# A change to a kernel

A Trainium2 kernel in raw Bass. Each change is traced through the code before it is run; then its result is given, and at the end why.

## The inputs

From the reference program:

~~~python
kernel_name = 'mk_xattn_ffn_d1_seqx_r4_7d4b97'
~~~

The reference program's inputs, by name, type and shape:

~~~text
x: float32 [4, 1024, 256]
ctx_1024: float32 [4, 77, 256]
mask_BxS2_bk0: bool [4, 77]
L0_xattn_Wq: float32 [256, 256]
L0_xattn_bq: float32 [256]
L0_xattn_Wk: float32 [256, 256]
L0_xattn_bk: float32 [256]
L0_xattn_Wv: float32 [256, 256]
L0_xattn_bv: float32 [256]
L0_xattn_Wo: float32 [256, 256]
L0_xattn_bo: float32 [256]
L0_ffn_Wr: float32 [256, 8]
L0_ffn_W1: float32 [8, 256, 1024]
L0_ffn_W2: float32 [8, 1024, 256]
~~~

## The kernel

This version passes the check below. Parts that the changes do not touch are left out, as marked.

~~~python
from contextlib import ExitStack
import numpy as np
import concourse.bass as bass
from concourse import mybir
from concourse.alu_op_type import AluOpType as ALU
F32 = mybir.dt.float32
BF16 = mybir.dt.bfloat16
I32 = mybir.dt.int32
U8 = mybir.dt.uint8
ACT = mybir.ActivationFunctionType
AX = mybir.AxisListType
P = 128
B, S, D = 4, 1024, 256
H = 16
DH = D // H
SK = 77
E, FF = 8, 1024
TOK = B * S
CAP = int(1.25 * TOK / E)
KD = D // P
HH = H // KD
TPG = 4
GT = TPG * P
NG = TOK // GT
GPB = S // GT
FC = FF // P
SC = CAP // P
MIN_TILES = 2
ROW = D + 4
MEAN, RSTD, GATE, TOKEN = D, D + 1, D + 2, D + 3
EPS = 1e-5
MASKED = -3.0e38
FAR = 65536.0
QUARTER = 32
HALF = 64
ROUNDS = 4
PIECES = 3
def wait(eng, sem, value):
    if value <= 0:
        return
    eng.wait_ge(sem, value)
def pipeline(step):
    def at(g):
        return g if 0 <= g < NG else None
    for g in range(-2, NG + 2):
        step(at(g + 2), at(g + 1), at(g), at(g - 1), at(g - 2))
def has(g):
    return g is not None
def next_expert(n):
    return n + 1 if n + 1 < E else None
def skipped_too(c, tiles):
    return 1 if c < tiles - 1 else SC - tiles + 1
def xattn_moe(nc, x, ctxT, mask, wqT, bq, wkT, bk, wvT, bv, woT, bo, wr, w1, w2, out):
    ctx = ExitStack()
    with ctx:
        def sb(name, shape, dt=F32):
            return ctx.enter_context(nc.sbuf_tensor(name, shape, dt))
        def sem(name):
            return ctx.enter_context(nc.semaphore(name))
        slots_dram = nc.dram_tensor("slot_rows", (E * CAP, ROW), F32, kind="Internal").ap()
        ident = sb("ident", [P, P])
        ident16 = sb("ident16", [P, P], BF16)
        before = sb("before", [P, P], BF16)
        ones = sb("ones", [P, P], BF16)
# ... lines 65 to 76 left out
        wr_sb = sb("wr_sb", [P, KD, E])
# ... lines 78 to 99 left out
        sums = sb("sums", [HALF, P])
        rsum = sb("rsum", [HALF, P])
        rows = [sb(f"rows{i}", [P, TPG, ROW]) for i in range(2)]
        t_sb = sb("t_sb", [P, TPG, D])
        tT = sb("tT", [P, KD, GT])
# ... lines 105 to 111 left out
        lgT = sb("lgT", [E, GT])
# ... lines 113 to 117 left out
        onehot = sb("onehot", [P, TPG, E], BF16)
        taken = sb("taken", [P, E], BF16)
        group_taken = sb("group_taken", [P, E])
        posm = sb("posm", [P, TPG, E])
# ... lines 122 to 131 left out
        attnU = shared[:, 2 * 4 * GT:].rearrange("p (r n) -> p r n", r=ROUNDS)
# ... lines 133 to 139 left out
        attnC = [attn_mem[:, i, :, :] for i in range(2)]
        recip = attn_mem[:, 2, :, :]
# ... lines 142 to 149 left out
        tps = ctx.enter_context(nc.psum_tensor("tps", [P, 4, 512], F32))
        nat = ctx.enter_context(nc.psum_tensor("nat", [P, 2, 512], F32))
        wk = [ctx.enter_context(nc.psum_tensor(f"wk{i}", [P, 512], F32)) for i in range(2)]
# ... lines 153 to 156 left out
        wq_loaded = sem("wq_loaded")
        w_attn_loaded = sem("w_attn_loaded")
        x_loaded = [sem(f"x_loaded{g}") for g in range(NG)]
        moved = [sem(f"moved{r}") for r in range(ROUNDS)]
        recip_spread = sem("recip_spread")
        slots_zeroed = sem("slots_zeroed")
        rows_free = sem("rows_free")
# ... lines 164 to 173 left out
        mask_ready = sem("mask_ready")
# ... lines 175 to 188 left out
        q_ready = sem("q_ready")
# ... lines 190 to 198 left out
        attnU_ready = sem("attnU_ready")
        rsum_ready = sem("rsum_ready")
        attn_ready = sem("attn_ready")
        proj_ps = sem("proj_ps")
        x1_ready = sem("x1_ready")
# ... lines 204 to 208 left out
        tT_ready = sem("tT_ready")
        lgT_ps = sem("lgT_ps")
        lgT_ready = sem("lgT_ready")
# ... lines 212 to 218 left out
        posm_ready = sem("posm_ready")
# ... lines 220 to 240 left out
        WQ_LOADS = 2
        ATTN_W_LOADS = 6
        K_LOADS = 3
        V_LOADS = 2
        MASK_LOADS = 1 + B
        MOVES = 16 * 5
        SPREADS = 16 * KD * TPG
        def group(g, j=0, n=TPG):
            return slice(TPG * g + j, TPG * g + j + n)
        def used_tiles(eng, n):
            return eng.value_load(tiles_used[0:1, n:n + 1], min_val=MIN_TILES, max_val=SC)
# ... lines 252 to 258 left out
        def _(sp):
            def load_x(g):
                sp.dma_start(x_sb[:, group(g), :], x_tiles[:, group(g), :]).then_inc(x_loaded[g], 16)
            sp.sem_inc(base_stored, 16)
            load_x(0)
            sp.dma_start(wq_sb[:, :, :], wqT.rearrange("(k p) n -> p k n", p=P)).then_inc(wq_loaded, 16)
            sp.dma_start(bq_sb[:, :], bq[:, :]).then_inc(wq_loaded, 16)
            load_x(1)
            for m in range(KD):
                for par in range(2):
                    sp.dma_start(wo_sb[par * HALF:(par + 1) * HALF, m, :], wo_parts[m, par]).then_inc(w_attn_loaded, 16)
            sp.dma_start(bo_sb[:, :], bo.rearrange("(a n) -> a n", a=1).broadcast_to([P, D])).then_inc(w_attn_loaded, 16)
            sp.dma_start(wr_sb[:, :, :], wr.rearrange("(k p) e -> p k e", p=P)).then_inc(w_attn_loaded, 16)
            for g in range(2, NG):
                load_x(g)
            sp.wait_ge(consts_set, 1)
            sp.dma_start(slots_dram.rearrange("(p s) r -> p s r", p=P),
                         zeros[:, None, :].broadcast_to([P, E * CAP // P, ROW])).then_inc(slots_zeroed, 16)
            def load_weights(n):
                sp.dma_start(w1_sb[n % 2][:, :, :], w1[n].rearrange("(k p) f -> p k f", p=P)).then_inc(w_loaded[n % 2], 16)
                sp.dma_start(w2_sb[n % 2][:, :, :], w2[n].rearrange("(c p) d -> p c d", p=P)).then_inc(w_loaded[n % 2], 16)
            def move(g, r):
                m, par = r // 2, r % 2
                wait(sp, attnU_ready, ROUNDS * g + r + 1)
                at = m * 32 + par * 16
                sp.dma_start(sums[at:at + 16, :], attnU[DH:P:QUARTER, r, :].rearrange("p (t n) -> p t n", t=TPG)
                             ).then_inc(moved[r], 16)
                wait(sp, proj_ps, 2 * (g - 1))
                for q in range(4):
                    to = par * HALF + q * DH
                    sp.dma_start(attnC[g % 2][to:to + DH, m, :], attnU[q * QUARTER:q * QUARTER + DH, r, :]).then_inc(moved[r], 16)
            def spread(g):
                wait(sp, rsum_ready, g + 1)
                wait(sp, attn_ready, KD * g)
                for m in range(KD):
                    for t in range(TPG):
                        sp.dma_start(recip[:, m, t * P:(t + 1) * P],
                                     rsum[m * 32 + t:m * 32 + 32:TPG, None, :].broadcast_to([HH, DH, P])
                                     ).then_inc(recip_spread, 16)
            def store_base(g):
                wait(sp, base_ready, g + 2)
                sp.dma_start(out_tiles[:, group(g), :], base[:, :, :]).then_inc(base_stored, 16)
            def load_slots(n):
                wait(sp, y_ready, SC * (n - 1))
                sp.dma_start(srow[n % 2], slots_dram[n * CAP:(n + 1) * CAP, :].rearrange("(s p) r -> p s r", p=P)
                             ).then_inc(srow_loaded[n % 2], 16)
            def step(a, n, c, r, o):
                if has(r):
                    move(r, 3)
                    spread(r)
                if c == 1:
                    load_weights(0)
                if c == 2:
                    load_weights(1)
                if has(o) and o > 0:
                    store_base(o - 1)
                if has(c):
                    for k in range(3):
                        move(c, k)
            pipeline(step)
            for par in range(2):
                sp.wait_ge(rows_sent[par], 16 * TOK // P // 2)
            for n in range(2):
                load_slots(n)
            store_base(NG - 1)
            for n in range(2, E):
                load_slots(n)
                load_weights(n)
            sp.wait_ge(base_stored, 16 * (NG + 1))
        @block.gpsimd
        def _(pool):
# ... lines 330 to 393 left out
            def free_rows(g):
                wait(pool, rows_sent[g % 2], 16 * TPG * (g // 2 + 1))
                pool.sem_inc(rows_free, 1)
# ... lines 397 to 447 left out
        def _(act):
# ... lines 449 to 456 left out
            def copy_xnT(g):
                for k in range(KD):
                    wait(act, xnT_ps, KD * g + k + 1)
                    act.copy(xnT[:, k, :], wk[k][:, :]).then_inc(xnT_ready, 1)
            def bias_query(g, m):
                wait(act, wq_loaded, 16 * WQ_LOADS)
                wait(act, q_ps, KD * g + m + 1)
                act.activation(qT[g % 2][:, m, :], wk[1][:, :], ACT.Identity, bias=bq_sb[:, m:m + 1]).then_inc(q_ready, 1)
            def copy_maxT(g):
                wait(act, maxT_ps, g + 1)
                act.copy(maxT[:, :], nat[:, 0, :]).then_inc(maxT_ready, 1)
            def exponentials(g, r):
                for i in range(2):
                    wait(act, scoresT_ps, 2 * (ROUNDS * g + r) + i + 1)
                    act.activation(probsT[0:SK, r % 2, 2 * i:2 * i + 2, :], tps[0:SK, 2 * i:2 * i + 2, :], ACT.Exp,
                                   bias=mask_key[:, g // GPB:g // GPB + 1]).then_inc(probsT_ready, 1)
            def copy_attn(g, r):
                wait(act, attn_ps, ROUNDS * g + r + 1)
                wait(act, moved[r], MOVES * g)
                act.copy(attnU[:, r, :], wk[1 if r < 2 else 0][:, :]).then_inc(attnU_ready, 1)
            def copy_tT(g):
                for k in range(KD):
                    wait(act, tT_ps, KD * g + k + 1)
                    act.copy(tT[:, k, :], wk[1 - k][:, :]).then_inc(tT_ready, 1)
            def step(a, n, c, r, o):
                if has(c):
                    copy_maxT(c)
                if has(o):
                    copy_tT(o)
                if c == 0:
                    act.wait_ge(mask_ready, 3)
                if has(c):
                    exponentials(c, 0)
                if has(n):
                    bias_query(n, 1)
                if has(o):
                    wait(act, lgT_ps, o + 1)
                    act.copy(lgT[:, :], wk[0][0:E, :]).then_inc(lgT_ready, 1)
                if has(c):
                    copy_attn(c, 0)
                    exponentials(c, 1)
                if has(o):
                    wait(act, lsh_ready, o + 1)
                    act.activation(lexp[:, :, :], lsh[:, :, :], ACT.Exp).then_inc(lexp_ready, 1)
                if has(c):
                    copy_attn(c, 1)
                    exponentials(c, 2)
                if has(a):
                    copy_xnT(a)
                if has(c):
                    copy_attn(c, 2)
                    exponentials(c, 3)
                if has(a):
                    bias_query(a, 0)
                if has(c):
                    copy_attn(c, 3)
            pipeline(step)
            def copy_tT_slots(n):
                for k in range(KD):
                    wait(act, tT_slots_ps, 3 * n + k + 1)
                    act.copy(tT_slots[n % 2][:, k, 0:4 * P], nat[:, k, :]).then_inc(tT_slots_ready, 1)
                wait(act, tT_slots_ps, 3 * n + 3)
                act.copy(tT_slots[n % 2][:, :, 4 * P:5 * P],
                         tps[:, 2, 0:KD * P].rearrange("p (k s) -> p k s", k=KD)).then_inc(tT_slots_ready, 1)
            def rectify_pair(n, i, tiles=None):
                wait(act, hidden_ps[0], SC * n + i + 1)
                act.activation(hidden[:, 4 * i:4 * i + 2, :], tps[:, 2 * i, :].rearrange("p (f s) -> p f s", f=2),
                               ACT.Relu).then_inc(hidden_ready[0], skipped_too(i, tiles) if tiles else 1)
            def rectify_low(n, c, tiles):
                wait(act, hidden_ps[0], SC * n + c + 1)
# ... lines 527 to 542 left out
        def _(dve):
# ... lines 544 to 559 left out
            def scale_keys():
                for m in range(KD):
                    dve.wait_ge(kT_ps, m + 1)
                    dve.tensor_scalar(kT[:, m, :], wk[m][:, 0:B * SK], bk_sb[:, m:m + 1], float(DH) ** -0.5,
                                      ALU.add, ALU.mult).then_inc(kT_ready, 1)
# ... lines 565 to 587 left out
            def row_maxima(g, k):
                j, m = k // KD, k % KD
                wait(dve, nat_ps, 2 * TPG * g + k + 1)
                if k == 0:
                    wait(dve, pieces_ready, g)
                dve.tensor_reduce(rowmax[:, j, :, m, :], nat_heads, AX.X, ALU.max).then_inc(rowmax_ready, 1)
            def split_maxima(g):
                flat = rowmax[:, :, :, :, :].rearrange("p t g m r -> p (t g) (m r)")
                rest = rest1[:, :, :, :, :].rearrange("p t g m r -> p (t g) (m r)")
                parts = max_nat[:, :, :].rearrange("p t (g c) -> p (t g) c", g=4)
                hi, mid, low = (parts[:, :, i * ROUNDS:(i + 1) * ROUNDS] for i in range(PIECES))
                wait(dve, rowmax_ready, 2 * TPG * (g + 1))
                wait(dve, maxT_ps, g)
                if g == 0:
                    dve.wait_ge(max_zeroed, 1)
                dve.tensor_copy(hi, flat).then_inc(piece_step, 1)
                wait(dve, piece_step, 3 * g + 1)
                dve.tensor_tensor(rest, flat, hi, ALU.subtract).then_inc(piece_step, 1)
                wait(dve, piece_step, 3 * g + 2)
                dve.tensor_copy(mid, rest).then_inc(piece_step, 1)
                wait(dve, piece_step, 3 * g + 3)
                dve.tensor_tensor(low, rest, mid, ALU.subtract).then_inc(pieces_ready, 1)
            def invert_sums(g):
                for r in range(ROUNDS):
                    wait(dve, moved[r], MOVES * (g + 1))
                wait(dve, recip_spread, SPREADS * g)
                dve.reciprocal(rsum[:, :], sums[:, :]).then_inc(rsum_ready, 1)
            def normalise_attn(g):
                wait(dve, recip_spread, SPREADS * (g + 1))
                for m in range(KD):
                    dve.tensor_tensor(attnC[g % 2][:, m, :], attnC[g % 2][:, m, :], recip[:, m, :], ALU.mult
                                      ).then_inc(attn_ready, 1)
            def add_residual(g, h):
                if h == 0:
                    wait(dve, xb_ready, g + 1)
                    wait(dve, rows_free, g + 1)
                    wait(dve, base_ready, g)
                wait(dve, proj_ps, 2 * g + h + 1)
                dve.tensor_tensor(rows[g % 2][:, 2 * h:2 * h + 2, 0:D], wk[0][:, :].rearrange("p (t d) -> p t d", t=2),
                                  x_sb[:, group(g, 2 * h, 2), :], ALU.add).then_inc(x1_ready, 1)
            def second_moments(g):
                r = rows[g % 2]
                wait(dve, x1_ready, 2 * g + 2)
                wait(dve, t_ready, g)
                for j in range(TPG):
                    last = dve.bn_stats(bn2[:, j, :], r[:, j, 0:D])
                last.then_inc(bn2_done, 1)
                wait(dve, bn2_done, g + 1)
                wait(dve, rstd2_step, 8 * g)
                for j in range(TPG):
                    last = dve.bn_aggr(mv2[:, j, :], bn2[:, j, :])
                last.then_inc(moments2, 1)
            def second_norm(g):
                r = rows[g % 2]
                wait(dve, rstd2_step, 8 * g + 8)
                wait(dve, tT_ps, KD * g)
                for j in range(TPG):
                    last = dve.tensor_scalar(t_sb[:, j, :], r[:, j, 0:D], r[:, j, MEAN:MEAN + 1], r[:, j, RSTD:RSTD + 1],
                                             ALU.subtract, ALU.mult)
                last.then_inc(t_ready, 1)
            def choose(g):
                logits = wk[1][:, 0:TPG * E].rearrange("p (t c) -> p t c", t=TPG)
                wait(dve, logits_ps, g + 1)
                dve.tensor_reduce(lmax[:, :], logits, AX.X, ALU.max).then_inc(choice_step, 1)
                wait(dve, choice_step, 3 * g + 1)
                dve.tensor_tensor(lsh[:, :, :], logits, lmax[:, :, None].broadcast_to([P, TPG, E]),
                                  ALU.subtract).then_inc(lsh_ready, 1)
                wait(dve, lsh_ready, g + 1)
                dve.scalar_tensor_tensor(cand[:, :, :], lsh[:, :, :], 0.0, rank[:, :, :], ALU.is_equal, ALU.mult
                                         ).then_inc(choice_step, 1)
                wait(dve, choice_step, 3 * g + 2)
                dve.tensor_reduce(cmax[:, :], cand[:, :, :], AX.X, ALU.max).then_inc(choice_step, 1)
                wait(dve, choice_step, 3 * g + 3)
                dve.tensor_tensor(onehot[:, :, :], cand[:, :, :], cmax[:, :, None].broadcast_to([P, TPG, E]),
                                  ALU.is_equal).then_inc(onehot_ready, 1)
            def masked_positions(g):
                wait(dve, prefix_ps, g + 1)
                dve.tensor_tensor(posm[:, :, :], wk[0][:, 0:TPG * E].rearrange("p (t e) -> p t e", t=TPG),
                                  onehot[:, :, :], ALU.mult).then_inc(posm_ready, 1)
                dve.tensor_reduce(group_taken[:, :], onehot[:, :, :].rearrange("p t e -> p e t"), AX.X, ALU.add)
            def place(g):
                r = rows[g % 2]
                wait(dve, lexp_ready, g + 1)
                dve.tensor_reduce(esum[:, :], lexp[:, :, :], AX.X, ALU.add)
                wait(dve, scales_ready, g + 1)
                dve.tensor_scalar(first[:, :], cmax[:, :], float(-CAP), float(E * CAP), ALU.mult, ALU.add).then_inc(place_step, 1)
                wait(dve, place_step, 3 * g + 1)
                dve.tensor_tensor(taken[:, :], taken[:, :], group_taken[:, :], ALU.add).then_inc(taken_ready, 1)
                dve.reciprocal(pmax[:, :], esum[:, :])
                dve.tensor_reduce(pos[:, :], posm[:, :, :], AX.X, ALU.add).then_inc(place_step, 1)
                wait(dve, place_step, 3 * g + 2)
                dve.tensor_scalar(keep[:, :], pos[:, :], float(CAP), None, ALU.is_lt)
                dve.tensor_scalar(past[:, :], pos[:, :], float(CAP), FAR, ALU.is_ge, ALU.mult)
                dve.tensor_tensor(slotf[:, :], first[:, :], pos[:, :], ALU.add).then_inc(place_step, 1)
                wait(dve, place_step, 3 * g + 3)
                dve.tensor_tensor(slot[g % 2][:, :], slotf[:, :], past[:, :], ALU.add)
                dve.tensor_tensor(r[:, :, GATE], pmax[:, :], keep[:, :], ALU.mult)
                dve.tensor_copy(r[:, :, TOKEN], token_no[:, group(g)]).then_inc(route_ready, 1)
            def step(a, n, c, r, o):
                if a == 0:
                    prepare_picks()
                if has(a):
                    first_moments(a)
                if a == 0:
                    scale_keys()
                    prepare_mask()
                    bias_values()
                if has(r):
                    invert_sums(r)
                if has(n):
                    row_maxima(n, 0)
                    row_maxima(n, 1)
                if has(r):
                    normalise_attn(r)
                if has(n):
                    row_maxima(n, 2)
                if has(r):
                    add_residual(r, 0)
                if has(o):
                    choose(o)
                if has(n):
                    row_maxima(n, 3)
                if has(r):
                    add_residual(r, 1)
                    second_moments(r)
                if has(n):
                    row_maxima(n, 4)
                if has(o):
                    masked_positions(o)
                if has(n):
                    row_maxima(n, 5)
                if has(o):
                    place(o)
                if has(n):
                    row_maxima(n, 6)
                if has(r):
                    second_norm(r)
                if has(n):
                    row_maxima(n, 7)
                    split_maxima(n)
            pipeline(step)
            def normalise_slots(n):
                r = srow[n % 2]
# ... lines 731 to 789 left out
        def _(pe):
# ... lines 791 to 805 left out
            def transpose_xn(g, c, r, o):
                wait(pe, xn_ready, g + 1)
                for k in range(KD):
                    if k == 0:
                        if has(o):
                            wait(pe, posm_ready, o + 1)
                        elif has(r):
                            wait(pe, x1_ready, 2 * r + 2)
                        else:
                            wait(pe, kT_ready, 1)
                    elif has(c):
                        wait(pe, attnU_ready, ROUNDS * c + 2)
                    else:
                        wait(pe, q_ready, KD * g)
                        wait(pe, kT_ready, KD)
                    for j in range(TPG):
                        last = pe.transpose(wk[k][:, j * P:(j + 1) * P], xn[:, j, k * P:(k + 1) * P], ident[:, :])
                    last.then_inc(xnT_ps, 1)
            def query(g, m, o):
                if m == 0:
                    wait(pe, wq_loaded, 16 * WQ_LOADS)
                    wait(pe, xnT_ready, KD * (g + 1))
                elif has(o):
                    wait(pe, tT_ready, KD * o + 1)
                else:
                    wait(pe, q_ready, KD * g + 1)
                for k in range(KD):
                    last = pe.matmul(wk[1][:, :], wq_sb[:, k, m * P:(m + 1) * P], xnT[:, k, :],
                                     start=(k == 0), stop=(k == KD - 1))
                last.then_inc(q_ps, 1)
            def natural_scores(g, k):
                j, m = k // KD, k % KD
                b = g // GPB
                wait(pe, q_ready, KD * g + (1 if k == 0 else KD))
                wait(pe, kblk_ready, KD * b + KD)
                wait(pe, rowmax_ready, 2 * TPG * g + k)
# ... lines 842 to 856 left out
            def transpose_maxima(g):
                wait(pe, pieces_ready, g + 1)
                for t in range(TPG):
                    last = pe.matmul(nat[:, 0, t * P:(t + 1) * P], max_nat[:, t, :], ident16[:, :], start=True, stop=True)
                last.then_inc(maxT_ps, 1)
            def scores(g, r):
                m, par = r // 2, r % 2
                b = g // GPB
                if r == 0:
                    wait(pe, maxT_ready, g + 1)
                    wait(pe, picks_ready, 3)
                wait(pe, probsT_ready, 2 * (ROUNDS * g + r))
                for q in range(4):
                    of = slice(q * QUARTER, (q + 1) * QUARTER)
                    pe.matmul(tps[0:SK, q, :], kblk[of, b, m, (q % 2) * 2 + par, :], qT[g % 2][of, m, :],
                              start=True, stop=False)
                for q in range(4):
                    of = slice(q * QUARTER, (q + 1) * QUARTER)
                    last = pe.matmul(tps[0:SK, q, :], minus_piece[of, r, :], maxT[of, :], start=False, stop=True)
                    if q % 2:
                        last.then_inc(scoresT_ps, 1)
            def weigh_values(g, r, a, n, r_, o):
                m, par = r // 2, r % 2
                if r == 0:
                    if has(n):
                        wait(pe, q_ready, KD * n + KD)
                    elif has(o):
                        wait(pe, tT_ready, KD * o + 1)
                if r == 1:
                    if has(o):
                        wait(pe, lsh_ready, o + 1)
                    else:
                        wait(pe, attnU_ready, ROUNDS * g + 1)
                if r == 2:
                    if has(a):
                        wait(pe, xnT_ready, KD * a + 1)
                    elif has(o):
                        wait(pe, posm_ready, o + 1)
                    elif has(r_):
                        wait(pe, x1_ready, 2 * r_ + 2)
                if r == 3:
                    wait(pe, attnU_ready, ROUNDS * g + 3)
                wait(pe, probsT_ready, 2 * (ROUNDS * g + r) + 2)
                bank = wk[1 if r < 2 else 0]
                for q in range(4):
                    h = m * HH + 2 * q + par
                    last = pe.matmul(bank[q * QUARTER:(q + 1) * QUARTER, :], v_ones[:, g // GPB, h, :], probsT[0:SK, r % 2, q, :],
                                     start=True, stop=True)
                last.then_inc(attn_ps, 1)
            def project(g, h, o):
                if h == 0:
                    wait(pe, attn_ready, KD * (g + 1))
                    if has(o):
                        wait(pe, lgT_ready, o + 1)
                else:
                    wait(pe, x1_ready, 2 * g + 1)
                for j in range(2):
                    for m in range(KD):
                        at = (2 * h + j) * P
                        last = pe.matmul(wk[0][:, j * D:(j + 1) * D], attnC[g % 2][:, m, at:at + P],
                                         wo_sb[:, m, :], start=(m == 0), stop=(m == KD - 1))
                last.then_inc(proj_ps, 1)
            def transpose_t(g, n, r):
                wait(pe, t_ready, g + 1)
                for k in range(KD):
                    if k == 0 and has(n):
                        wait(pe, q_ready, KD * n + 1)
                    if k == 1 and has(r):
                        wait(pe, attnU_ready, ROUNDS * (r + 1))
                    for j in range(TPG):
                        last = pe.transpose(wk[1 - k][:, j * P:(j + 1) * P], t_sb[:, j, k * P:(k + 1) * P], ident[:, :])
                    last.then_inc(tT_ps, 1)
            def router_logits(g):
                wait(pe, tT_ready, KD * (g + 1))
                for k in range(KD):
                    last = pe.matmul(wk[0][0:E, :], wr_sb[:, k, :], tT[:, k, :], start=(k == 0), stop=(k == KD - 1))
                last.then_inc(lgT_ps, 1)
            def transpose_logits(g, c):
                wait(pe, lgT_ready, g + 1)
                if has(c):
                    wait(pe, attnU_ready, ROUNDS * c + 1)
                for j in range(TPG):
                    last = pe.transpose(wk[1][:, j * E:(j + 1) * E], lgT[:, j * P:(j + 1) * P], ident[0:E, 0:E])
                last.then_inc(logits_ps, 1)
            def count_before(g, r):
                wait(pe, onehot_ready, g + 1)
                wait(pe, taken_ready, g + 1)
                if has(r):
                    wait(pe, x1_ready, 2 * r + 2)
                pe.matmul(wk[0][:, 0:TPG * E], before[:, :], onehot[:, :, :], start=True, stop=False)
                for j in range(TPG):
                    pe.matmul(wk[0][:, j * E:(j + 1) * E], ones[:, :], taken[:, :], start=False, stop=False)
                for j in range(1, TPG):
                    for i in range(j):
                        last = pe.matmul(wk[0][:, j * E:(j + 1) * E], ones[:, :], onehot[:, i, :], start=False,
                                         stop=(j == TPG - 1 and i == j - 1))
                last.then_inc(prefix_ps, 1)
            def step(a, n, c, r, o):
                if a == 0:
                    keys()
                    pe.wait_ge(ident_ready, 1)
                if has(o):
                    transpose_t(o, n, r)
                if has(c):
                    scores(c, 0)
                if has(n):
                    query(n, 1, o)
                    if n == 0:
                        values()
                    natural_scores(n, 0)
                if has(o):
                    router_logits(o)
                if has(n):
                    natural_scores(n, 1)
                if has(c):
                    weigh_values(c, 0, a, n, r, o)
                    scores(c, 1)
                if has(n):
                    natural_scores(n, 2)
                if has(r):
                    if r == 0:
                        pe.wait_ge(w_attn_loaded, 16 * ATTN_W_LOADS)
                    project(r, 0, o)
                if has(o):
                    transpose_logits(o, c)
                if has(n):
                    natural_scores(n, 3)
                if has(r):
                    project(r, 1, o)
                if has(c):
                    weigh_values(c, 1, a, n, r, o)
                    scores(c, 2)
                if has(n):
                    natural_scores(n, 4)
                if has(o):
                    count_before(o, r)
                if has(n):
                    natural_scores(n, 5)
                if has(a):
                    transpose_xn(a, c, r, o)
                if has(n):
                    natural_scores(n, 6)
                if has(c):
                    weigh_values(c, 2, a, n, r, o)
                    scores(c, 3)
                if has(n):
                    natural_scores(n, 7)
                if has(a):
                    query(a, 0, o)
                if has(c):
                    weigh_values(c, 3, a, n, r, o)
                if has(n):
                    transpose_maxima(n)
            pipeline(step)
            def transpose_slots(n):
                wait(pe, t_slots_ready, n + 1)
                wait(pe, tT_slots_ready, 3 * n)
# ... lines 1014 to 1071 left out
def kernel(x, ctx_1024, mask_BxS2_bk0, L0_xattn_Wq, L0_xattn_bq, L0_xattn_Wk, L0_xattn_bk, L0_xattn_Wv, L0_xattn_bv,
# ... lines 1073 to 1087 left out
    args = [nc.dram_tensor(name, a.shape, mybir.dt.from_np(a.dtype), kind="ExternalInput").ap() for name, a in arrays.items()]
    args.append(nc.dram_tensor("out_x", (B, S, D), F32, kind="ExternalOutput").ap())
# ... lines 1090 to 1093 left out
~~~

## The check

Each version is built for the chip and then run in the instruction-level simulator with its race detector on. The run must end, and the outputs must be finite and agree with the reference within bounds. A version can fail by a data race, a semaphore race, a deadlock, NaN or inf, wrong values, a read of memory that it has not written, or a refusal by the build. The simulator fills memory that was never written with NaN and refuses most reads of bytes that still belong to an earlier tile.

## Change 1, to the kernel above

~~~diff
--- before.py
+++ after.py
@@ -58,6 +58,8 @@
         def sem(name):
             return ctx.enter_context(nc.semaphore(name))
         slots_dram = nc.dram_tensor("slot_rows", (E * CAP, ROW), F32, kind="Internal").ap()
+        strips_dram = nc.dram_tensor("strips", (2, ROUNDS, P, GT), F32, kind="Internal").ap()
+        rsum_dram = nc.dram_tensor("inverse_sums", (HALF, P), F32, kind="Internal").ap()
         ident = sb("ident", [P, P])
         ident16 = sb("ident16", [P, P], BF16)
         before = sb("before", [P, P], BF16)
@@ -157,7 +159,10 @@
         wq_loaded = sem("wq_loaded")
         w_attn_loaded = sem("w_attn_loaded")
         x_loaded = [sem(f"x_loaded{g}") for g in range(NG)]
-        moved = [sem(f"moved{r}") for r in range(ROUNDS)]
+        strip_stored = [sem(f"strip_stored{r}") for r in range(ROUNDS)]
+        packed = [sem(f"packed{i}") for i in range(2)]
+        sums_loaded = sem("sums_loaded")
+        rsum_stored = sem("rsum_stored")
         recip_spread = sem("recip_spread")
         slots_zeroed = sem("slots_zeroed")
         rows_free = sem("rows_free")
@@ -243,8 +248,6 @@
         K_LOADS = 3
         V_LOADS = 2
         MASK_LOADS = 1 + B
-        MOVES = 16 * 5
-        SPREADS = 16 * KD * TPG
         def group(g, j=0, n=TPG):
             return slice(TPG * g + j, TPG * g + j + n)
         def used_tiles(eng, n):
@@ -277,24 +280,29 @@
             def load_weights(n):
                 sp.dma_start(w1_sb[n % 2][:, :, :], w1[n].rearrange("(k p) f -> p k f", p=P)).then_inc(w_loaded[n % 2], 16)
                 sp.dma_start(w2_sb[n % 2][:, :, :], w2[n].rearrange("(c p) d -> p c d", p=P)).then_inc(w_loaded[n % 2], 16)
-            def move(g, r):
+            def store_strips(g, r):
+                wait(sp, attnU_ready, ROUNDS * g + r + 1)
+                sp.dma_start(strips_dram[g % 2, r], attnU[:, r, :]).then_inc(strip_stored[r], 16)
+            def pack_strips(g, r):
                 m, par = r // 2, r % 2
-                wait(sp, attnU_ready, ROUNDS * g + r + 1)
-                at = m * 32 + par * 16
-                sp.dma_start(sums[at:at + 16, :], attnU[DH:P:QUARTER, r, :].rearrange("p (t n) -> p t n", t=TPG)
-                             ).then_inc(moved[r], 16)
+                wait(sp, strip_stored[r], 16 * (g + 1))
                 wait(sp, proj_ps, 2 * (g - 1))
-                for q in range(4):
-                    to = par * HALF + q * DH
-                    sp.dma_start(attnC[g % 2][to:to + DH, m, :], attnU[q * QUARTER:q * QUARTER + DH, r, :]).then_inc(moved[r], 16)
+                sp.dma_start(attnC[g % 2][par * HALF:(par + 1) * HALF, m, :],
+                             strips_dram[g % 2, r].rearrange("(q x) n -> q x n", q=4)[:, 0:DH, :]).then_inc(packed[g % 2], 16)
+            def load_sums(g):
+                wait(sp, rsum_ready, g)
+                for r in range(ROUNDS):
+                    wait(sp, strip_stored[r], 16 * (g + 1))
+                sp.dma_start(sums[:, :], strips_dram[g % 2].rearrange("r (q x) n -> r q x n", q=4)[:, :, DH, :]
+                             ).then_inc(sums_loaded, 16)
             def spread(g):
                 wait(sp, rsum_ready, g + 1)
+                sp.dma_start(rsum_dram, rsum[:, :]).then_inc(rsum_stored, 16)
+                wait(sp, rsum_stored, 16 * (g + 1))
                 wait(sp, attn_ready, KD * g)
+                by_row = rsum_dram.rearrange("(m x t) n -> x m (t n)", m=KD, t=TPG)
                 for m in range(KD):
-                    for t in range(TPG):
-                        sp.dma_start(recip[:, m, t * P:(t + 1) * P],
-                                     rsum[m * 32 + t:m * 32 + 32:TPG, None, :].broadcast_to([HH, DH, P])
-                                     ).then_inc(recip_spread, 16)
+                    sp.dma_start(recip[:, m, :], by_row[:, m, :][:, None, :].broadcast_to([HH, DH, GT])).then_inc(recip_spread, 16)
             def store_base(g):
                 wait(sp, base_ready, g + 2)
                 sp.dma_start(out_tiles[:, group(g), :], base[:, :, :]).then_inc(base_stored, 16)
@@ -303,18 +311,20 @@
                 sp.dma_start(srow[n % 2], slots_dram[n * CAP:(n + 1) * CAP, :].rearrange("(s p) r -> p s r", p=P)
                              ).then_inc(srow_loaded[n % 2], 16)
             def step(a, n, c, r, o):
-                if has(r):
-                    move(r, 3)
-                    spread(r)
                 if c == 1:
                     load_weights(0)
                 if c == 2:
                     load_weights(1)
+                if has(r):
+                    spread(r)
                 if has(o) and o > 0:
                     store_base(o - 1)
                 if has(c):
-                    for k in range(3):
-                        move(c, k)
+                    for k in range(ROUNDS):
+                        store_strips(c, k)
+                        if k == ROUNDS - 1:
+                            load_sums(c)
+                        pack_strips(c, k)
             pipeline(step)
             for par in range(2):
                 sp.wait_ge(rows_sent[par], 16 * TOK // P // 2)
@@ -472,44 +482,45 @@
                                    bias=mask_key[:, g // GPB:g // GPB + 1]).then_inc(probsT_ready, 1)
             def copy_attn(g, r):
                 wait(act, attn_ps, ROUNDS * g + r + 1)
-                wait(act, moved[r], MOVES * g)
-                act.copy(attnU[:, r, :], wk[1 if r < 2 else 0][:, :]).then_inc(attnU_ready, 1)
+                wait(act, strip_stored[r], 16 * g)
+                act.copy(attnU[:, r, :], wk[1 if r == 2 else 0][:, :]).then_inc(attnU_ready, 1)
             def copy_tT(g):
                 for k in range(KD):
                     wait(act, tT_ps, KD * g + k + 1)
                     act.copy(tT[:, k, :], wk[1 - k][:, :]).then_inc(tT_ready, 1)
             def step(a, n, c, r, o):
-                if has(c):
-                    copy_maxT(c)
+                if c == 0:
+                    act.wait_ge(mask_ready, 3)
+                if has(c):
+                    exponentials(c, 0)
+                if has(n):
+                    bias_query(n, 1)
+                if has(c):
+                    copy_attn(c, 0)
                 if has(o):
                     copy_tT(o)
-                if c == 0:
-                    act.wait_ge(mask_ready, 3)
-                if has(c):
-                    exponentials(c, 0)
-                if has(n):
-                    bias_query(n, 1)
+                if has(c):
+                    exponentials(c, 1)
                 if has(o):
                     wait(act, lgT_ps, o + 1)
-                    act.copy(lgT[:, :], wk[0][0:E, :]).then_inc(lgT_ready, 1)
-                if has(c):
-                    copy_attn(c, 0)
-                    exponentials(c, 1)
+                    act.copy(lgT[:, :], wk[1][0:E, :]).then_inc(lgT_ready, 1)
+                if has(c):
+                    copy_attn(c, 1)
+                    exponentials(c, 2)
                 if has(o):
                     wait(act, lsh_ready, o + 1)
                     act.activation(lexp[:, :, :], lsh[:, :, :], ACT.Exp).then_inc(lexp_ready, 1)
                 if has(c):
-                    copy_attn(c, 1)
-                    exponentials(c, 2)
-                if has(a):
-                    copy_xnT(a)
-                if has(c):
                     copy_attn(c, 2)
                     exponentials(c, 3)
                 if has(a):
+                    copy_xnT(a)
+                if has(c):
+                    copy_attn(c, 3)
+                if has(n):
+                    copy_maxT(n)
+                if has(a):
                     bias_query(a, 0)
-                if has(c):
-                    copy_attn(c, 3)
             pipeline(step)
             def copy_tT_slots(n):
                 for k in range(KD):
@@ -608,12 +619,12 @@
                 wait(dve, piece_step, 3 * g + 3)
                 dve.tensor_tensor(low, rest, mid, ALU.subtract).then_inc(pieces_ready, 1)
             def invert_sums(g):
-                for r in range(ROUNDS):
-                    wait(dve, moved[r], MOVES * (g + 1))
-                wait(dve, recip_spread, SPREADS * g)
+                wait(dve, sums_loaded, 16 * (g + 1))
+                wait(dve, rsum_stored, 16 * g)
                 dve.reciprocal(rsum[:, :], sums[:, :]).then_inc(rsum_ready, 1)
             def normalise_attn(g):
-                wait(dve, recip_spread, SPREADS * (g + 1))
+                wait(dve, recip_spread, 16 * KD * (g + 1))
+                wait(dve, packed[g % 2], 16 * ROUNDS * (g // 2 + 1))
                 for m in range(KD):
                     dve.tensor_tensor(attnC[g % 2][:, m, :], attnC[g % 2][:, m, :], recip[:, m, :], ALU.mult
                                       ).then_inc(attn_ready, 1)
@@ -662,7 +673,7 @@
                                   ALU.is_equal).then_inc(onehot_ready, 1)
             def masked_positions(g):
                 wait(dve, prefix_ps, g + 1)
-                dve.tensor_tensor(posm[:, :, :], wk[0][:, 0:TPG * E].rearrange("p (t e) -> p t e", t=TPG),
+                dve.tensor_tensor(posm[:, :, :], wk[1][:, 0:TPG * E].rearrange("p (t e) -> p t e", t=TPG),
                                   onehot[:, :, :], ALU.mult).then_inc(posm_ready, 1)
                 dve.tensor_reduce(group_taken[:, :], onehot[:, :, :].rearrange("p t e -> p e t"), AX.X, ALU.add)
             def place(g):
@@ -692,39 +703,40 @@
                     scale_keys()
                     prepare_mask()
                     bias_values()
+                if has(o):
+                    second_norm(o)
+                if has(n):
+                    row_maxima(n, 0)
                 if has(r):
                     invert_sums(r)
                 if has(n):
-                    row_maxima(n, 0)
                     row_maxima(n, 1)
+                    row_maxima(n, 2)
                 if has(r):
                     normalise_attn(r)
                 if has(n):
-                    row_maxima(n, 2)
+                    row_maxima(n, 3)
+                if has(o):
+                    choose(o)
+                if has(n):
+                    row_maxima(n, 4)
                 if has(r):
                     add_residual(r, 0)
-                if has(o):
-                    choose(o)
-                if has(n):
-                    row_maxima(n, 3)
+                if has(n):
+                    row_maxima(n, 5)
+                    row_maxima(n, 6)
                 if has(r):
                     add_residual(r, 1)
-                    second_moments(r)
-                if has(n):
-                    row_maxima(n, 4)
+                if has(n):
+                    row_maxima(n, 7)
                 if has(o):
                     masked_positions(o)
                 if has(n):
-                    row_maxima(n, 5)
+                    split_maxima(n)
+                if has(r):
+                    second_moments(r)
                 if has(o):
                     place(o)
-                if has(n):
-                    row_maxima(n, 6)
-                if has(r):
-                    second_norm(r)
-                if has(n):
-                    row_maxima(n, 7)
-                    split_maxima(n)
             pipeline(step)
             def normalise_slots(n):
                 r = srow[n % 2]
@@ -807,26 +819,26 @@
                 wait(pe, xn_ready, g + 1)
                 for k in range(KD):
                     if k == 0:
-                        if has(o):
-                            wait(pe, posm_ready, o + 1)
-                        elif has(r):
+                        if has(r):
                             wait(pe, x1_ready, 2 * r + 2)
+                        elif has(c):
+                            wait(pe, attnU_ready, ROUNDS * c + 2)
                         else:
                             wait(pe, kT_ready, 1)
+                    elif has(o):
+                        wait(pe, posm_ready, o + 1)
                     elif has(c):
-                        wait(pe, attnU_ready, ROUNDS * c + 2)
+                        wait(pe, attnU_ready, ROUNDS * c + 3)
                     else:
                         wait(pe, q_ready, KD * g)
                         wait(pe, kT_ready, KD)
                     for j in range(TPG):
                         last = pe.transpose(wk[k][:, j * P:(j + 1) * P], xn[:, j, k * P:(k + 1) * P], ident[:, :])
                     last.then_inc(xnT_ps, 1)
-            def query(g, m, o):
+            def query(g, m):
                 if m == 0:
                     wait(pe, wq_loaded, 16 * WQ_LOADS)
                     wait(pe, xnT_ready, KD * (g + 1))
-                elif has(o):
-                    wait(pe, tT_ready, KD * o + 1)
                 else:
                     wait(pe, q_ready, KD * g + 1)
                 for k in range(KD):
@@ -875,39 +887,37 @@
                     last = pe.matmul(tps[0:SK, q, :], minus_piece[of, r, :], maxT[of, :], start=False, stop=True)
                     if q % 2:
                         last.then_inc(scoresT_ps, 1)
-            def weigh_values(g, r, a, n, r_, o):
+            def weigh_values(g, r, a, o):
                 m, par = r // 2, r % 2
                 if r == 0:
-                    if has(n):
-                        wait(pe, q_ready, KD * n + KD)
-                    elif has(o):
-                        wait(pe, tT_ready, KD * o + 1)
+                    wait(pe, attnU_ready, ROUNDS * g)
                 if r == 1:
                     if has(o):
+                        wait(pe, tT_ready, KD * (o + 1))
+                    wait(pe, attnU_ready, ROUNDS * g + 1)
+                if r == 2:
+                    if has(o):
                         wait(pe, lsh_ready, o + 1)
-                    else:
-                        wait(pe, attnU_ready, ROUNDS * g + 1)
-                if r == 2:
+                if r == 3:
                     if has(a):
                         wait(pe, xnT_ready, KD * a + 1)
-                    elif has(o):
-                        wait(pe, posm_ready, o + 1)
-                    elif has(r_):
-                        wait(pe, x1_ready, 2 * r_ + 2)
-                if r == 3:
-                    wait(pe, attnU_ready, ROUNDS * g + 3)
+                    elif g > 0:
+                        wait(pe, x1_ready, 2 * g)
+                    wait(pe, attnU_ready, ROUNDS * g + 2)
                 wait(pe, probsT_ready, 2 * (ROUNDS * g + r) + 2)
-                bank = wk[1 if r < 2 else 0]
+                bank = wk[1 if r == 2 else 0]
                 for q in range(4):
                     h = m * HH + 2 * q + par
                     last = pe.matmul(bank[q * QUARTER:(q + 1) * QUARTER, :], v_ones[:, g // GPB, h, :], probsT[0:SK, r % 2, q, :],
                                      start=True, stop=True)
                 last.then_inc(attn_ps, 1)
-            def project(g, h, o):
+            def project(g, h, c, o):
                 if h == 0:
                     wait(pe, attn_ready, KD * (g + 1))
-                    if has(o):
-                        wait(pe, lgT_ready, o + 1)
+                    if has(c):
+                        wait(pe, attnU_ready, ROUNDS * c + 2)
+                    elif has(o):
+                        wait(pe, tT_ready, KD * (o + 1))
                 else:
                     wait(pe, x1_ready, 2 * g + 1)
                 for j in range(2):
@@ -916,97 +926,104 @@
                         last = pe.matmul(wk[0][:, j * D:(j + 1) * D], attnC[g % 2][:, m, at:at + P],
                                          wo_sb[:, m, :], start=(m == 0), stop=(m == KD - 1))
                 last.then_inc(proj_ps, 1)
-            def transpose_t(g, n, r):
+            def transpose_t(g, n, c, r):
                 wait(pe, t_ready, g + 1)
                 for k in range(KD):
-                    if k == 0 and has(n):
-                        wait(pe, q_ready, KD * n + 1)
-                    if k == 1 and has(r):
-                        wait(pe, attnU_ready, ROUNDS * (r + 1))
+                    if k == 0:
+                        if has(n):
+                            wait(pe, q_ready, KD * n + 2)
+                        elif has(c):
+                            wait(pe, attnU_ready, ROUNDS * c - 1)
+                        wait(pe, posm_ready, g)
+                    elif has(c):
+                        wait(pe, attnU_ready, ROUNDS * c + 1)
+                    else:
+                        wait(pe, attnU_ready, ROUNDS * NG)
+                        wait(pe, x1_ready, 2 * (g + 1))
                     for j in range(TPG):
                         last = pe.transpose(wk[1 - k][:, j * P:(j + 1) * P], t_sb[:, j, k * P:(k + 1) * P], ident[:, :])
                     last.then_inc(tT_ps, 1)
             def router_logits(g):
                 wait(pe, tT_ready, KD * (g + 1))
                 for k in range(KD):
-                    last = pe.matmul(wk[0][0:E, :], wr_sb[:, k, :], tT[:, k, :], start=(k == 0), stop=(k == KD - 1))
+                    last = pe.matmul(wk[1][0:E, :], wr_sb[:, k, :], tT[:, k, :], start=(k == 0), stop=(k == KD - 1))
                 last.then_inc(lgT_ps, 1)
-            def transpose_logits(g, c):
+            def transpose_logits(g):
                 wait(pe, lgT_ready, g + 1)
-                if has(c):
-                    wait(pe, attnU_ready, ROUNDS * c + 1)
                 for j in range(TPG):
                     last = pe.transpose(wk[1][:, j * E:(j + 1) * E], lgT[:, j * P:(j + 1) * P], ident[0:E, 0:E])
                 last.then_inc(logits_ps, 1)
-            def count_before(g, r):
+            def count_before(g, c):
                 wait(pe, onehot_ready, g + 1)
                 wait(pe, taken_ready, g + 1)
-                if has(r):
-                    wait(pe, x1_ready, 2 * r + 2)
-                pe.matmul(wk[0][:, 0:TPG * E], before[:, :], onehot[:, :, :], start=True, stop=False)
+                if has(c):
+                    wait(pe, attnU_ready, ROUNDS * c + 3)
+                pe.matmul(wk[1][:, 0:TPG * E], before[:, :], onehot[:, :, :], start=True, stop=False)
                 for j in range(TPG):
-                    pe.matmul(wk[0][:, j * E:(j + 1) * E], ones[:, :], taken[:, :], start=False, stop=False)
+                    pe.matmul(wk[1][:, j * E:(j + 1) * E], ones[:, :], taken[:, :], start=False, stop=False)
                 for j in range(1, TPG):
                     for i in range(j):
-                        last = pe.matmul(wk[0][:, j * E:(j + 1) * E], ones[:, :], onehot[:, i, :], start=False,
+                        last = pe.matmul(wk[1][:, j * E:(j + 1) * E], ones[:, :], onehot[:, i, :], start=False,
                                          stop=(j == TPG - 1 and i == j - 1))
                 last.then_inc(prefix_ps, 1)
             def step(a, n, c, r, o):
                 if a == 0:
                     keys()
                     pe.wait_ge(ident_ready, 1)
-                if has(o):
-                    transpose_t(o, n, r)
                 if has(c):
                     scores(c, 0)
                 if has(n):
-                    query(n, 1, o)
+                    query(n, 1)
                     if n == 0:
                         values()
                     natural_scores(n, 0)
+                if has(c):
+                    weigh_values(c, 0, a, o)
+                if has(n):
+                    natural_scores(n, 1)
+                if has(o):
+                    transpose_t(o, n, c, r)
+                if has(c):
+                    scores(c, 1)
+                if has(n):
+                    natural_scores(n, 2)
                 if has(o):
                     router_logits(o)
-                if has(n):
-                    natural_scores(n, 1)
-                if has(c):
-                    weigh_values(c, 0, a, n, r, o)
-                    scores(c, 1)
-                if has(n):
-                    natural_scores(n, 2)
+                if has(c):
+                    weigh_values(c, 1, a, o)
+                if has(n):
+                    natural_scores(n, 3)
+                if has(c):
+                    scores(c, 2)
+                if has(o):
+                    transpose_logits(o)
+                if has(n):
+                    natural_scores(n, 4)
                 if has(r):
                     if r == 0:
                         pe.wait_ge(w_attn_loaded, 16 * ATTN_W_LOADS)
-                    project(r, 0, o)
+                    project(r, 0, c, o)
+                if has(n):
+                    natural_scores(n, 5)
+                if has(c):
+                    weigh_values(c, 2, a, o)
+                    scores(c, 3)
+                if has(n):
+                    natural_scores(n, 6)
+                if has(r):
+                    project(r, 1, c, o)
+                if has(n):
+                    natural_scores(n, 7)
                 if has(o):
-                    transpose_logits(o, c)
-                if has(n):
-                    natural_scores(n, 3)
-                if has(r):
-                    project(r, 1, o)
-                if has(c):
-                    weigh_values(c, 1, a, n, r, o)
-                    scores(c, 2)
-                if has(n):
-                    natural_scores(n, 4)
-                if has(o):
-                    count_before(o, r)
-                if has(n):
-                    natural_scores(n, 5)
+                    count_before(o, c)
                 if has(a):
                     transpose_xn(a, c, r, o)
-                if has(n):
-                    natural_scores(n, 6)
-                if has(c):
-                    weigh_values(c, 2, a, n, r, o)
-                    scores(c, 3)
-                if has(n):
-                    natural_scores(n, 7)
+                if has(c):
+                    weigh_values(c, 3, a, o)
+                if has(n):
+                    transpose_maxima(n)
                 if has(a):
-                    query(a, 0, o)
-                if has(c):
-                    weigh_values(c, 3, a, n, r, o)
-                if has(n):
-                    transpose_maxima(n)
+                    query(a, 0)
             pipeline(step)
             def transpose_slots(n):
                 wait(pe, t_slots_ready, n + 1)
~~~

### Trace

1. Hunks in order.
- Two Internal DRAM tensors: `strips` (2, 4, 128, 512) and `inverse_sums` (64, 128).
- Semaphores: `moved` goes; `strip_stored[r]`, `packed[2]`, `sums_loaded`, `rsum_stored` come. `MOVES` and `SPREADS` go.
- SP: `move` becomes `store_strips`, `pack_strips`, `load_sums`; `spread` goes through DRAM; `step` is reordered.
- ACT: `copy_attn` uses wk[1] only for r == 2; `lgT` comes from wk[1]; `copy_maxT(n)` runs a step earlier.
- DVE: new waits in `invert_sums` and `normalise_attn`; posm from wk[1]; `second_norm` moves from r to o.
- PE: new banks, waits and order for almost every wk user.

2. Do the strided views address the same values?
- `load_sums`: source (r, q, n) at row 32q+16, 4·4·512 = 8192 elements; target 64·128 = 8192. In flat order, sums row = 16r+4q+t. The old row was `m*32+par*16` + 4q+t, and 32m+16par = 16r. Same.
- `pack_strips`: (q, 0:16, 512) into 64 partitions at par·64, so q·16+d, the old `to`.
- `by_row`: row 32m+4x+t goes to partitions 16x..16x+15, column 128t+n; the old slice `m*32+t : m*32+32 : 4` gave the same.
- Source and target of `load_sums` differ in rank and last dim (512 against 128). The replaced copies already paired [16,128] with [4,4,128]; the Trainium skill does not say what the builder asks of the last dim. A small risk stays open.

3. Are the DRAM round trips ordered? The skill's DMA page says two DMAs on one queue are unordered and only the full count proves landing. `pack_strips` waits `strip_stored[r], 16*(g+1)`; `load_sums` waits all four; `spread` waits `rsum_stored, 16*(g+1)` before reading `rsum_dram`. Each read follows a full count.

4. Can strips[g%2] be overwritten by g+2 while g's packs or sums load still read it? For g = 0, store(2, 0) is issued in step c=2 after `spread(1)`, which waits `rsum_ready` 2. That increment is DVE's invert(1), queued after normalise(0), which waited `packed[0]` 64, and after invert(0), which waited `sums_loaded` 16. Closed. `rsum_dram`: store(1) also needs `rsum_ready` 2, after DVE waited `recip_spread` 32. Closed.

5. SBUF reuse around these DMAs.
- attnU[:, r]: `copy_attn` waits `strip_stored[r], 16*g`, the previous store.
- sums: `load_sums(g)` waits `rsum_ready, g`, the previous inversion.
- rsum: the inversion waits `rsum_stored, 16*g`.
- recip: `wait(sp, attn_ready, KD*g)`.
- attnC[g%2]: `proj_ps, 2*(g-1)` covers project(g-2).

6. Could another increment meet a shared wait? `packed[g%2]` gets four increments per group and is awaited at the total 64(g//2+1). Packs of g+2 wait `proj_ps` 2(g+1), hence after normalise(g) passed. `strip_stored[r]`, `sums_loaded` and `rsum_stored` have one DMA outstanding; `recip_spread` has two, awaited together at 32(g+1). None found.

7. wk[1] in a middle step (g=3: a=5, n=4, c=3, r=2, o=1), PE order: query(4,1), tT k=0, router, logits, weigh 2, count, xn k=1, query(5,0).
- query(4,1): `q_ready` 9 = bias_query(4,0) has read.
- tT k=0: `q_ready` 10.
- router: `tT_ready` 4.
- logits: `lgT_ready` 2.
- weigh 2: `lsh_ready` 2, which follows both reads of `logits`.
- count: `attnU_ready` 15 = copy_attn(3,2).
- xn k=1: `posm_ready` 2.
- query(5,0): `xnT_ready` 12.

8. wk[0] in the same step: weigh 0, tT k=1, weigh 1, project 0, project 1, xn k=0, weigh 3.
- weigh 0: `attnU_ready` 12.
- tT k=1: 13.
- weigh 1: `tT_ready` 4.
- project 0: `attnU_ready` 14.
- project 1: `x1_ready` 5.
- xn k=0: `x1_ready` 6.
- weigh 3: `xnT_ready` 11.
All name the last reader of the bank. PE matmuls finish in order by the skill's TensorE page, so counts on PE hold.

9. First steps. g=0 (a=2, n=1, c=0): weigh(0,0) has no effective attnU wait, and the previous wk[0] user is xn(1) k=0; query(1,0) already waited `xnT_ready` 4. weigh(0,2) has no o branch; the previous wk[1] user is query(1,1), and natural_scores(1,1) waited `q_ready` 4. xn(2): attnU 2 and 3. At g=1 project(0,0) waits attnU 6.

10. Last steps. g=7 (c=7, r=6, o=5): tT k=0 waits attnU 27 = copy_attn(6,2) and `posm_ready` 5, both step 6 users. weigh(7,3): `x1_ready` 14 = project(6,1) read. g=8 (r=7, o=6): tT k=0 `posm_ready` 6; k=1 attnU 32 and `x1_ready` 14; project(7,0) `tT_ready` 14. g=9: `x1_ready` 16. Nothing is left unguarded.

11. Other buffers under the new order. exponentials(c,2) refills probsT[0] after scores(c,2), which PE issues after weigh(c,0). copy_maxT(n) overwrites maxT after transpose_maxima(n), behind scores(c,3). nat bank 0: scores(c,0) waits `maxT_ready, g+1` ahead of natural_scores(n,0). qT[c%2]: query(a,0) follows all scores(c). t_sb: `tT_ps, KD*g`. rows[o%2] stays held until place(o), which DVE runs after second_norm(o).

12. Deadlock?
- ACT needs tT after copy_attn(c,0); PE issues weigh 0 before transpose_t, whose k=1 wants exactly copy_attn(c,0).
- weigh 1 wants exponentials(c,1), after copy_tT. count wants copy_attn(c,2), after lexp, which wants choose.
- DVE's choose sits after max 3, matching PE's logits after natural 3. max 4 precedes residual 0; max 6 precedes residual 1, as natural 6 precedes project 1. split follows masked(o); transpose_maxima follows count.
- SP: spread(r) wants invert(r), which wants load_sums(r) from the previous step, and packs want `proj_ps` of a past step.
No cycle among the printed lines.

13. Pool's order is left out. second_norm(o) needs `rstd2_step` 8o+8, fed by second_moments of the previous step; moments still precedes place. No printed line makes Pool need t. load_weights(0) now runs before spread(0), but after SP waited attnU 4 in store_strips(0,3); what w1_sb may share is left out.

14. Weighing: every moved bank and every DRAM hop has a naming wait. The riskiest new access is the overwrite of strips[g%2] two groups later, closed by `wait(sp, rsum_ready, g + 1)` in `spread` behind DVE's `packed` wait. Residual doubt: the unequal `load_sums` shapes and Pool's unseen order. The forecast is a pass.

Verdict before the run: it passes the check (chance of passing: 80 in 100).

### Result

The version passed the check. It also gave the right result on a Trainium2 chip.

## Why change 1 passed

A near version failed with a semaphore race:

~~~text
SemaphoreRace: SP (I-102) increments semaphore 117:packed from 64 to 80 and is not ordered after DVE (I-2170)'s wait for it >= 64, which can be met by SP (I-74) (incremented it to 16), SP (I-78) (incremented it to 32), SP (I-82) (incremented it to 48), SP (I-91) (incremented it to 64) and also by SP (I-78) (incremented it to 32), SP (I-82) (incremented it to 48), SP (I-91) (incremented it to 64) and this update: on hardware the wait may pass after either.
~~~

From that version to this one:

~~~diff
--- before.py
+++ after.py
@@ -161,5 +161,5 @@
         x_loaded = [sem(f"x_loaded{g}") for g in range(NG)]
         strip_stored = [sem(f"strip_stored{r}") for r in range(ROUNDS)]
-        packed = sem("packed")
+        packed = [sem(f"packed{i}") for i in range(2)]
         sums_loaded = sem("sums_loaded")
         rsum_stored = sem("rsum_stored")
@@ -289,5 +289,5 @@
                 wait(sp, proj_ps, 2 * (g - 1))
                 sp.dma_start(attnC[g % 2][par * HALF:(par + 1) * HALF, m, :],
-                             strips_dram[g % 2, r].rearrange("(q x) n -> q x n", q=4)[:, 0:DH, :]).then_inc(packed, 16)
+                             strips_dram[g % 2, r].rearrange("(q x) n -> q x n", q=4)[:, 0:DH, :]).then_inc(packed[g % 2], 16)
             def load_sums(g):
                 wait(sp, rsum_ready, g)
@@ -625,5 +625,5 @@
             def normalise_attn(g):
                 wait(dve, recip_spread, 16 * KD * (g + 1))
-                wait(dve, packed, 16 * ROUNDS * (g + 1))
+                wait(dve, packed[g % 2], 16 * ROUNDS * (g // 2 + 1))
                 for m in range(KD):
                     dve.tensor_tensor(attnC[g % 2][:, m, :], attnC[g % 2][:, m, :], recip[:, m, :], ALU.mult
~~~

The weak place is the count that tells `normalise_attn` that its four packed strips have landed. In the near version every group incremented one `packed`.

For group 0, DVE waited for 16·4·1 = 64. For group 1, `wait(sp, proj_ps, 2 * (g - 1))` is a wait for 0, which `wait` skips. SP had passed `rsum_ready` 1 in `spread(0)`, but `invert_sums` waits on `sums_loaded` and `rsum_stored`, not on the packs. So nothing placed group 1's first pack after DVE's wait, or after the increments of group 0's packs that the wait counts. The message shows it: I-102 raises `packed` from 64 to 80, and the wait can also be met with that update and without I-74. I-102 is likely the pack of group 1, round 0. The DMA page gives the same rule for the chip: a count shared by two DMAs in flight can pass before the earlier one has landed. No chip run of the near version is shown.

Here `packed[g % 2]` holds one parity. Its next increments come from group g+2, whose pack waits `proj_ps` at 2(g+1). Both halves of `project(g)` come first, and project waits `attn_ready, KD * (g + 1)`, which follows DVE's wait. That wait, at 64(g//2+1), can be met only by its own groups' packs.

The trace in hindsight. The forecast was right. Step 6 decided it: it asked whether another increment could meet a shared wait and gave the chain "Packs of g+2 wait `proj_ps` 2(g+1), hence after normalise(g) passed". The near version had the same `proj_ps` wait, but there the packs of group g+1, which that chain does not hold back, raised the same semaphore; the split by parity is what makes the chain enough. Step 14 nevertheless ranked the overwrite of strips[g%2] as riskier. The build and run settle step 2's open doubt about the unequal `load_sums` shapes. Step 13 rested on left-out Pool lines and on what w1_sb may share; the pass shows no fault there in the simulator, and the chip run gave the right result.

To carry over. When four waits, each on its own round's semaphore, are replaced by one wait on a count shared by all rounds and groups, check that every later group's DMA on that semaphore is issued after the wait has passed or after the increments that the wait counts. If one is not, as in the near version, a semaphore per buffer slot needs the slot's reuse wait to follow the consumer's wait or the increments it counts.
